# Graph network, stacked windowed LSTM and top-1 mixture of experts

A Trainium2 kernel in raw Bass, and a series of changes to it. Each change is traced through the code, then its result is given.

The kernel walks the batch in groups of four and overlaps the groups: the graph part (G) of group i + 1, the LSTM of group i, and the expert part of group i - 1, whose second half ends as T for group i - 2. Each body has 11 steps, with an LSTM step in each where group i exists, and in each step every engine but sync walks the same slot of `FILL` for the other stages. The tensor engine multiplies float32 data as high and low parts into four gate banks, three fill banks and one accumulator bank; the scalar and vector engines empty them, GpSimd normalizes and stores, and the sync engine loads. Semaphores alone order the engines. `ready` and `drained` count units per group in `UNIT` order, 8 for G and 13 for an expert half, and T shares its counters with B.

## The inputs

The reference program's inputs, by name, type and shape:

~~~text
x: float32 [32, 256, 128]
adj: float32 [256, 256]
L0_gnn_Wg0: float32 [128, 128]
L0_gnn_bg0: float32 [128]
L0_gnn_Wg1: float32 [128, 128]
L0_gnn_bg1: float32 [128]
L0_gnn_Wih: float32 [4, 512, 128]
L0_gnn_Whh: float32 [4, 512, 128]
L0_gnn_bih: float32 [4, 512]
L0_gnn_bhh: float32 [4, 512]
L0_ffn_router_w: float32 [32, 128]
L0_ffn_router_b: float32 [32]
L0_ffn_W1: float32 [32, 128, 32]
L0_ffn_b1: float32 [32, 32]
L0_ffn_W2: float32 [32, 32, 128]
L0_ffn_b2: float32 [32, 128]
~~~

## The kernel

This version passes the check below.

~~~python
from contextlib import ExitStack
import concourse.bass as bass
from concourse import mybir
F32 = mybir.dt.float32
F32R = mybir.dt.float32r
BF16 = mybir.dt.bfloat16
ALU = mybir.AluOpType
ACT = mybir.ActivationFunctionType
AX = mybir.AxisListType
P = 128
GB = 4
HALF = 512
EPS = 1e-5
UNPICKED = -1e30
I_, F_, G_, O_ = 0, 1, 2, 3
def lstm_steps(max_p):
    steps = [(1, 0, 0), (1, 0, 1)]
    for p in range(2, max_p + 1):
        steps += [(p, s, None) for s in range(p)]
    return steps
def gates_of(s):
    return (I_, G_, O_) if s == 0 else (I_, G_, F_, O_)
STEPS = lstm_steps(4)
NSTEP = len(STEPS)
TILE = {}
for _n, (_p, _s, _c) in enumerate(STEPS):
    for _q in gates_of(_s):
        TILE[_n, _q] = len(TILE)
NTILE = len(TILE)
def tile_before(n, gate):
    for m in range(n - 1, -1, -1):
        if (m, gate) in TILE:
            return 0, TILE[m, gate]
    return 1, max(t for (m, q), t in TILE.items() if q == gate)
STAGE_GROUP = {"G": 1, "A": -1, "B": -1, "T": -2}
FILL = [
    "Gs T:m3 A:t Gf",
    "T:m4 T:m5 T:m6",
    "A:x T:m7",
    "A:l T:f G:y0 A:o T:e G:y1 B:t A:m0",
    "G:w0 A:m1",
    "B:x G:w1 A:m2 A:m3",
    "B:l A:m4 G:z0 A:m5 B:o",
    "A:m6 G:z1",
    "A:m7 G:a0",
    "A:f G:a1 B:m0 A:e",
    "B:m1 B:m2",
]
FILL = [[(u[0], u.replace(":", "")[1:]) for u in slot.split()] for slot in FILL]
assert max(n for n, slot in enumerate(FILL) for u in slot if u[0] == "T") <= \
    min(n for n, slot in enumerate(FILL) for u in slot if u[0] == "B")
NEQ = 8
GNN_UNITS = ["y0", "y1", "w0", "w1", "z0", "z1", "a0", "a1"]
EXP_UNITS = ["t", "x", "l", "o"] + [f"m{k}" for k in range(NEQ)] + ["e"]
UNIT = {"G": {u: n for n, u in enumerate(GNN_UNITS)}}
UNIT["A"] = UNIT["B"] = UNIT["T"] = {u: n for n, u in enumerate(EXP_UNITS)}
NGNN, NEXP = len(GNN_UNITS), len(EXP_UNITS)
def bank_of(stage, unit):
    return 1 + int(unit[1]) % 2 if unit[0] == "m" else 0
FLAT = [(st, u) for slot in FILL for st, u in slot if u in UNIT[st]]
def bank_before(stage, unit, present):
    at = FLAT.index((stage, unit))
    for back in range(3):
        for st, u in reversed(FLAT[:at] if back == 0 else FLAT):
            if bank_of(st, u) == bank_of(stage, unit) and present(st, back):
                return st, u, back
    return None
SETUP = ["adj", "bm0", "wg0", "wg1", "bias"] + [f"ih{p}" for p in range(4)] + \
        [f"hh{p}" for p in range(1, 4)] + ["router", "w1", "w2", "b2"]
SETUP_AT = {name: n + 1 for n, name in enumerate(SETUP)}
SETUP_PE = ["adj", "bm0", "bias"] + [f"ih{p}" for p in range(4)] + [f"hh{p}" for p in range(1, 4)]
SETUP_PE_AT = {name: n + 1 for n, name in enumerate(SETUP_PE)}
SETUP_ACT = ["adj", "wg0", "wg1"] + [f"ih{p}" for p in range(4)] + [f"hh{p}" for p in range(1, 4)] + \
            ["router", "w1", "w2"]
SETUP_ACT_AT = {name: n + 1 for n, name in enumerate(SETUP_ACT)}
def gnn_lstm_moe(nc, x, adj, Wg0, bg0, Wg1, bg1, Wih, Whh, bih, bhh, router_w, router_b, W1, b1, W2, b2, out):
    B, T, D = x.shape
    NG = B // GB
    TOK = GB * T
    KT = T // P
    TILES = TOK // P
    E, _, HE = W1.shape
    EQ = E * HE // P
    EPT = P // HE
    MP = Wih.shape[0]
    assert D == P and KT == 2 and TILES == 8 and EQ == 8 and MP == 4 and TOK == 2 * HALF and E == 32
    ctx = ExitStack()
    with ctx:
        def sb(name, shape, dt=F32):
            return ctx.enter_context(nc.sbuf_tensor(name, shape, dt))
        def sem(name):
            return ctx.enter_context(nc.semaphore(name))
        ident = sb("ident", [P, P])
        ident16 = sb("ident16", [P, P], BF16)
        ones_r = sb("ones_r", [P, P], F32R)
        adjT_hi, adjT_lo = (sb(f"adjT_{v}", [P, KT, T], F32R) for v in ("hi", "lo"))
        wg_hi, wg_lo = (sb(f"wg_{v}", [P, 2, P], F32R) for v in ("hi", "lo"))
        wih_hi, wih_lo = (sb(f"wih_{v}", [P, MP, 4 * P], F32R) for v in ("hi", "lo"))
        whh_hi, whh_lo = (sb(f"whh_{v}", [P, MP - 1, 4 * P], F32R) for v in ("hi", "lo"))
        w1_hi, w1_lo = (sb(f"w1_{v}", [P, E * HE], F32R) for v in ("hi", "lo"))
        w2_hi, w2_lo = (sb(f"w2_{v}", [P, EQ, P], F32R) for v in ("hi", "lo"))
        rT_hi, rT_lo = (sb(f"rT_{v}", [P, E], F32R) for v in ("hi", "lo"))
        wg_raw = sb("wg_raw", [P, 2, P])
        adj_raw = sb("adj_raw", [P, KT, T])
        r_raw = sb("r_raw", [E, P])
        b_raw = sb("b_raw", [4 * MP, 2, P])
        bsum = sb("bsum", [4 * MP, P])
        rb = sb("rb", [P, E])
        bg0col = sb("bg0col", [P, 1])
        bg1row = sb("bg1row", [P, P])
        bm0 = sb("bm0", [P, T])
        gbias = sb("gbias", [P, 4 * MP])
        b1_raw = sb("b1_raw", [3 * E, HE])
        b2_raw = sb("b2_raw", [3 * E, P])
        b1_rest = sb("b1_rest", [3 * E, 2, HE])
        b2_rest = sb("b2_rest", [3 * E, 2, P])
        b1_part = sb("b1_part", [3 * E, 3, HE], BF16)
        b2_part = sb("b2_part", [3 * E, 3, P], BF16)
        b1_sel = sb("b1_sel", [3 * E, EQ, EPT, HE], BF16)
        b2_sel = sb("b2_sel", [3 * E, P], BF16)
        rank = sb("rank", [P, E])
        half_neg = sb("half_neg", [P, TILES])
        pause = sb("pause", [P, 1])
        pool_pause = sb("pool_pause", [P, 1])
        x_nat = sb("x_nat", [P, TILES, P])
        HT = TILES // 2
        st1 = sb("st1", [P, TILES, 6])
        mv1 = sb("mv1", [P, TILES, 2])
        ve1 = sb("ve1", [P, TILES])
        rs1 = sb("rs1", [P, TILES])
        xn = sb("xn", [P, TILES, P])
        xn_hi, xn_lo = (sb(f"xn_{v}", [P, TILES, P], F32R) for v in ("hi", "lo"))
        yz_hi, yz_lo = (sb(f"yz_{v}", [P, 2, HALF], F32R) for v in ("hi", "lo"))
        gf = sb("gf", [P, 2, HALF])
        h1_hi, h1_lo = (sb(f"h1_{v}", [P, 2, HALF], F32R) for v in ("hi", "lo"))
        hin_hi, hin_lo = (sb(f"hin_{v}", [P, TOK], F32R) for v in ("hi", "lo"))
        hb_hi, hb_lo = (sb(f"hb_{v}", [P, T, GB], F32R) for v in ("hi", "lo"))
        gact = sb("gact", [P, 2, 4, HALF])
        cell = sb("cell", [P, HALF])
        ig = sb("ig", [P, HALF])
        fc = sb("fc", [P, HALF])
        tc = sb("tc", [P, HALF])
        hf = sb("hf", [P, HALF])
        hs_hi, hs_lo = (sb(f"hs_{v}", [P, HALF], F32R) for v in ("hi", "lo"))
        hfull = sb("hfull", [P, GB, T])
        x_res = sb("x_res", [P, TILES, P])
        x2 = sb("x2", [P, TILES, P])
        st2 = sb("st2", [P, TILES, 6])
        mv2 = sb("mv2", [P, TILES, 2])
        ve2 = sb("ve2", [P, TILES])
        rs2 = sb("rs2", [P, TILES])
        xn2 = sb("xn2", [P, TILES, P])
        xT_hi, xT_lo = (sb(f"xT_{v}", [P, TOK], F32R) for v in ("hi", "lo"))
        lg = sb("lg", [P, TILES, E])
        lmax = sb("lmax", [P, TILES, 1])
        cand = sb("cand", [P, TILES, E])
        best = sb("best", [P, TILES, 1])
        oh3 = sb("oh3", [P, TILES, 3 * E], BF16)
        ohT = sb("ohT", [3 * E, TOK], BF16)
        hm_hi, hm_lo = (sb(f"hm_{v}", [P, 2, HALF], F32R) for v in ("hi", "lo"))
        orel = sb("orel", [P, HALF])
        obuf = sb("obuf", [P, TILES, P])
        wih_raw = gact[:, 0, :, :].rearrange("p q (r c) -> p (q r) c", c=P)
        whh_raw = gact[:, 1, :, :].rearrange("p q (r c) -> p (q r) c", c=P)
        w1_raw = obuf[:, :, :].rearrange("p a b -> p (a b)")
        w2_raw = xn2
        gate_ps = [ctx.enter_context(nc.psum_tensor(f"gate_ps{q}", [P, HALF], F32)) for q in range(4)]
        fill_ps = [ctx.enter_context(nc.psum_tensor(f"fill_ps{q}", [P, HALF], F32)) for q in range(3)]
        acc_ps = ctx.enter_context(nc.psum_tensor("acc_ps", [P, HALF], F32))
        adj_loaded, w_loaded = sem("adj_loaded"), sem("w_loaded")
        xnat_loaded, xres_loaded = sem("xnat_loaded"), sem("xres_loaded")
        const_made = sem("const_made")
        b1_split = sem("b1_split")
        b1_sel_made = sem("b1_sel_made")
        setup_pe, setup_hi, setup_done = sem("setup_pe"), sem("setup_hi"), sem("setup_done")
        dve_tmp = sem("dve_tmp")
        ln1_stat, ln1_aggr, ln1_var, ln1_rstd = sem("ln1_stat"), sem("ln1_aggr"), sem("ln1_var"), sem("ln1_rstd")
        ln1_read, ln1_hi, xn_ready = sem("ln1_read"), sem("ln1_hi"), sem("xn_ready")
        gnn_biased, gnn_hi = sem("gnn_biased"), sem("gnn_hi")
        gate_ready, gate_done = sem("gate_ready"), sem("gate_done")
        prod_ready, cell_ready, tanh_ready = sem("prod_ready"), sem("cell_ready"), sem("tanh_ready")
        hf_ready, h_hi_ready, h_lo_ready = sem("hf_ready"), sem("h_hi_ready"), sem("h_lo_ready")
        hfull_ready = sem("hfull_ready")
        def by_half(name):
            a, b = sem(name + "_a"), sem(name + "_b")
            return {"A": a, "B": b, "T": b}
        ready, drained = by_half("ready"), by_half("drained")
        ready["G"], drained["G"] = sem("ready_g"), sem("drained_g")
        ln2_stat, ln2_aggr, ln2_var, ln2_rstd = by_half("ln2_stat"), by_half("ln2_aggr"), by_half("ln2_var"), by_half("ln2_rstd")
        xn2_ready, xT_hi_ready, oh_step = by_half("xn2_ready"), by_half("xT_hi_ready"), by_half("oh_step")
        hm_hi_ready, w2_used = by_half("hm_hi_ready"), by_half("w2_used")
        acc_ready, orel_ready = by_half("acc_ready"), by_half("orel_ready")
        stored = by_half("stored")
        x_v = x.rearrange("(n b) (k s) d -> n s (b k) d", b=GB, s=P)
        out_v = out.rearrange("(n b) (k s) d -> n s (b k) d", b=GB, s=P)
        def columns(n):
            p, s, chunk = STEPS[n]
            return HALF if p == 1 else (T // p) * GB
        def tokens(hi_or_lo, n, last=False):
            p, s, chunk = STEPS[n]
            if p == 1:
                v = hi_or_lo if last is False else hi_or_lo[:, :, :].rearrange("p t b -> p (t b)")
                return v[:, chunk * HALF:(chunk + 1) * HALF]
            a = p - 1 if last else s
            return hi_or_lo[:, a:a + p * (T // p - 1) + 1:p, :]
        def as_tokens(flat, n):
            return flat if STEPS[n][0] == 1 else flat.rearrange("p (t b) -> p t b", b=GB)
        def is_last(n):
            p, s, _ = STEPS[n]
            return s == p - 1
        def wait(eng, s, g, per_group, value):
            if isinstance(g, int):
                if per_group * g + value > 0:
                    eng.wait_ge(s, per_group * g + value)
            else:
                eng.wait_ge(s, g * per_group + value)
        def per_group(stage):
            return NGNN if stage == "G" else NEXP
        def is_ready(eng, stage, g, unit):
            wait(eng, ready[stage], g, per_group(stage), UNIT[stage][unit] + 1)
        def is_drained(eng, stage, g, unit):
            wait(eng, drained[stage], g, per_group(stage), UNIT[stage][unit] + 1)
        def x2_is_taken(eng, g):
            if not (isinstance(g, int) and g < 0):
                is_drained(eng, "A", g, "t")
                is_drained(eng, "B", g, "t")
        def exists(stage, i):
            return not isinstance(i, int) or 0 <= i + STAGE_GROUP[stage] < NG
        def bank_is_free(eng, i, stage, unit):
            at = bank_before(stage, unit, lambda st, back: exists(st, i - back))
            if at is not None:
                st, u, back = at
                is_drained(eng, st, i - back + STAGE_GROUP[st], u)
        def fill(slot, i, do):
            for stage, unit in FILL[slot]:
                if exists(stage, i):
                    do(i, stage, i + STAGE_GROUP[stage], unit)
        def half_of(stage):
            return 0 if stage == "A" else 1
        block = ctx.enter_context(nc.Block())
        def run(eng, body):
            for i in range(-1, 3):
                body(i)
            with eng.Fori(3, NG - 1) as i:
                body(i)
            for i in range(NG - 1, NG + 2):
                body(i)
        def has_lstm(i):
            return not isinstance(i, int) or 0 <= i < NG
        @block.sync
        def _(sp):
            sp.dma_start(adj_raw[:, :, :], adj.rearrange("(k t) s -> t k s", t=P)).then_inc(adj_loaded, 16)
            sp.dma_start(x_nat[:, :, :], x_v[0]).then_inc(xnat_loaded, 16)
            loads = [
                (wg_raw[:, 0, :], Wg0), (wg_raw[:, 1, :], Wg1),
                (bg0col[:, :], bg0.rearrange("(h a) -> h a", a=1)),
                (bg1row[:, :], bg1.partition_broadcast(P)),
                (b_raw[:, 0, :], bih.rearrange("p (q h) -> (p q) h", h=P)),
                (b_raw[:, 1, :], bhh.rearrange("p (q h) -> (p q) h", h=P)),
                (wih_raw, Wih.rearrange("p (q a) h -> a (p q) h", a=P)),
                (whh_raw, Whh.rearrange("p (q a) h -> a (p q) h", a=P)),
                (r_raw[:, :], router_w), (rb[:, :], router_b.partition_broadcast(P)),
                (w1_raw.rearrange("p (e h) -> p e h", h=HE), W1.rearrange("e d h -> d e h")),
                (w2_raw[:, :, :], W2.rearrange("(q e) h d -> (e h) q d", e=EPT)),
            ]
            loads += [(b1_raw[E * r:E * r + E, :], b1) for r in range(3)]
            loads += [(b2_raw[E * r:E * r + E, :], b2) for r in range(3)]
            for dst, src in loads:
                sp.dma_start(dst, src).then_inc(w_loaded, 16)
            assert len(loads) == N_LOADS
            def body(i):
                if exists("G", i) and not (isinstance(i, int) and i == -1):
                    wait(sp, ln1_read, i + 1, 1, 0)
                    sp.dma_start(x_nat[:, :, :], x_v[i + 1]).then_inc(xnat_loaded, 16)
                if exists("A", i):
                    x2_is_taken(sp, i - 2)
                    sp.dma_start(x_res[:, :, :], x_v[i - 1]).then_inc(xres_loaded, 16)
            run(sp, body)
        @block.gpsimd
        def _(pool):
            nc.gpsimd.memset(ident[:, :], 0.0).then_inc(const_made, 1)
            nc.gpsimd.memset(ident16[:, :], 0.0).then_inc(const_made, 1)
            nc.gpsimd.memset(ones_r[:, :].bitcast(F32), 1.0).then_inc(const_made, 1)
            nc.gpsimd.memset(half_neg[:, :], -0.5).then_inc(const_made, 1)
            nc.gpsimd.iota(rank[:, :], pattern=[[-1, E]], base=E, channel_multiplier=0,
                           allow_small_or_imprecise_dtypes=True).then_inc(const_made, 1)
            pool.wait_ge(const_made, 5)
            for m in (ident, ident16):
                nc.gpsimd.affine_select(out=m[:, :], in_=m[:, :], compare_op=ALU.not_equal, fill=1.0, base=0,
                                        pattern=[[-1, P]], channel_multiplier=1).then_inc(const_made, 1)
            def scale(g, src, mv, ve, rs, dst, a, b, var, rstd, done):
                wait(pool, var, g, 1, 1)
                nc.gpsimd.tensor_tensor(rs[:, a:b], ve[:, a:b], half_neg[:, a:b], ALU.pow).then_inc(rstd, 1)
                wait(pool, rstd, g, 1, 1)
                nc.gpsimd.tensor_tensor(pool_pause[:, :], half_neg[:, 0:1], half_neg[:, 0:1], ALU.add)
                for j in range(a, b):
                    last = nc.gpsimd.tensor_scalar(dst[:, j, :], src[:, j, :], mv[:, j, 0:1], rs[:, j:j + 1],
                                                   ALU.subtract, ALU.mult)
                last.then_inc(done, 1)
            def unit(i, stage, g, u):
                if (stage, u) == ("G", "s"):
                    wait(pool, drained["G"], g, NGNN, 0)
                    scale(g, x_nat, mv1, ve1, rs1, xn, 0, TILES, ln1_var, ln1_rstd, ln1_read)
                elif (stage, u) == ("G", "f"):
                    wait(pool, ln1_hi, g, 1, 1)
                    nc.gpsimd.tensor_tensor(xn_lo[:, :, :], xn[:, :, :], xn_hi[:, :, :].bitcast(F32), ALU.subtract)\
                        .then_inc(xn_ready, 1)
                elif stage in "AB" and u == "t":
                    a = half_of(stage) * HT
                    scale(g, x2, mv2, ve2, rs2, xn2, a, a + HT, ln2_var[stage], ln2_rstd[stage], xn2_ready[stage])
                elif stage in "ABT" and u == "e":
                    is_drained(pool, stage, g, "e")
                    a = half_of(stage) * HT
                    pool.dma_start(out_v[g][:, a:a + HT, :], obuf[:, a:a + HT, :]).then_inc(stored[stage], 16)
            def whole_h(g):
                wait(pool, h_lo_ready, g, NSTEP, NSTEP)
                if not (isinstance(g, int) and g == 0):
                    is_ready(pool, "A", g - 1, "t")
                    is_ready(pool, "B", g - 1, "t")
                o = hfull[:, :, :].rearrange("p b t -> p t b")
                nc.gpsimd.tensor_tensor(o, hb_hi[:, :, :].bitcast(F32), hb_lo[:, :, :].bitcast(F32), ALU.add)\
                    .then_inc(hfull_ready, 1)
            def selector():
                pool.wait_ge(b1_split, 1)
                pool.wait_ge(xn_ready, 1)
                for r in range(3):
                    if r > 0:
                        pool.wait_ge(b1_sel_made, r)
                    src = b1_part[E * r:E * r + E, r, :].unsqueeze(1).to_broadcast([E, E, HE])
                    nc.gpsimd.affine_select(
                        out=b1_sel[E * r:E * r + E, :, :, :].rearrange("p q e h -> p (q e) h"), in_=src,
                        compare_op=ALU.is_equal, fill=UNPICKED if r == 0 else 0.0, base=0,
                        pattern=[[-1, E], [0, HE]], channel_multiplier=1).then_inc(b1_sel_made, 1)
                pool.wait_ge(b1_sel_made, 3)
            def body(i):
                for n in range(NSTEP):
                    fill(n, i, unit)
                if has_lstm(i):
                    whole_h(i)
                if isinstance(i, int) and i == -1:
                    selector()
            run(pool, body)
            for stage in "AB":
                pool.wait_ge(stored[stage], 16 * NG)
        @block.tensor
        def _(pe):
            def three(o, w_hi, w_lo, r_hi, r_lo, start, stop):
                nc.tensor.matmul(o, w_hi, r_hi, start=start, stop=False)
                nc.tensor.matmul(o, w_lo, r_hi, start=False, stop=False)
                return nc.tensor.matmul(o, w_hi, r_lo, start=False, stop=stop)
            pe.wait_ge(const_made, 7)
            pe.wait_ge(adj_loaded, 16)
            for k in range(KT):
                for t in range(KT):
                    mm = nc.tensor.transpose(fill_ps[0][:, k * T + t * P:k * T + t * P + P],
                                             adj_raw[:, t, k * P:k * P + P], ident[:, :])
            mm.then_inc(setup_pe, 1)
            pe.wait_ge(setup_done, SETUP_AT["adj"])
            for k in range(KT):
                nc.tensor.matmul(fill_ps[1][:, 0:T], ones_r[:, :], adjT_hi[:, k, :], start=(k == 0), stop=False)
                mm = nc.tensor.matmul(fill_ps[1][:, 0:T], ones_r[:, :], adjT_lo[:, k, :], start=False, stop=(k == KT - 1))
            mm.then_inc(setup_pe, 1)
            pe.wait_ge(w_loaded, 16 * N_LOADS)
            pe.wait_ge(dve_tmp, 1)
            nc.tensor.transpose(fill_ps[2][:, 0:E], r_raw[:, :], ident[0:E, 0:E])
            nc.tensor.transpose(fill_ps[2][:, E:E + 4 * MP], bsum[:, :], ident[0:4 * MP, 0:4 * MP])\
                .then_inc(setup_pe, 1)
            for n, name in enumerate(SETUP_PE[3:]):
                raw, p = (wih_raw, int(name[2])) if name[0] == "i" else (whh_raw, int(name[2]))
                if n >= 4:
                    pe.wait_ge(setup_done, SETUP_AT[SETUP_PE[3 + n - 4]])
                for q in range(4):
                    mm = nc.tensor.transpose(gate_ps[n % 4][:, q * P:q * P + P], raw[:, 4 * p + q, :], ident[:, :])
                mm.then_inc(setup_pe, 1)
            def gnn(i, g, unit):
                kind, u = unit[0], int(unit[1])
                bank_is_free(pe, i, "G", unit)
                if kind == "y":
                    wait(pe, xn_ready, g, 1, 1)
                    for bb in range(2):
                        o = fill_ps[0][:, bb * T:bb * T + T]
                        for k in range(KT):
                            j = (2 * u + bb) * KT + k
                            mm = three(o, xn_hi[:, j, :], xn_lo[:, j, :], adjT_hi[:, k, :], adjT_lo[:, k, :],
                                       k == 0, k == KT - 1)
                elif kind == "w":
                    is_drained(pe, "G", g, f"y{u}")
                    mm = three(fill_ps[0][:, :], wg_hi[:, 0, :], wg_lo[:, 0, :], yz_hi[:, u, :], yz_lo[:, u, :], True, True)
                elif kind == "z":
                    is_drained(pe, "G", g, f"w{u}")
                    for j in range(2 * KT):
                        c = slice(j * P, j * P + P)
                        mm = three(fill_ps[0][:, c], h1_hi[:, u, c], h1_lo[:, u, c], wg_hi[:, 1, :], wg_lo[:, 1, :],
                                   True, True)
                else:
                    is_drained(pe, "G", g, f"z{u}")
                    for bb in range(2):
                        o = fill_ps[0][:, bb * T:bb * T + T]
                        for k in range(KT):
                            c = slice((bb * KT + k) * P, (bb * KT + k) * P + P)
                            mm = three(o, yz_hi[:, u, c], yz_lo[:, u, c], adjT_hi[:, k, :], adjT_lo[:, k, :],
                                       k == 0, k == KT - 1)
                mm.then_inc(ready["G"], 1)
            def gates_x(g, n):
                p, s, _ = STEPS[n]
                N = columns(n)
                if p == 1:
                    is_drained(pe, "G", g, "a1")
                    r_hi, r_lo = tokens(hin_hi, n), tokens(hin_lo, n)
                else:
                    r_hi, r_lo = tokens(hb_hi, n), tokens(hb_lo, n)
                    if s == 0:
                        wait(pe, h_lo_ready, g, NSTEP, n)
                for q in gates_of(s):
                    back, t = tile_before(n, q)
                    wait(pe, gate_done, g, NTILE, t + 1 - back * NTILE)
                    c = slice(q * P, q * P + P)
                    mm = three(as_tokens(gate_ps[q][:, 0:N], n), wih_hi[:, p - 1, c], wih_lo[:, p - 1, c],
                               r_hi, r_lo, True, s == 0)
                    if s == 0:
                        mm.then_inc(gate_ready, 1)
            def gates_h(g, n):
                p, s, _ = STEPS[n]
                N = columns(n)
                wait(pe, h_hi_ready, g, NSTEP, n)
                for q in gates_of(s):
                    c = slice(q * P, q * P + P)
                    nc.tensor.matmul(gate_ps[q][:, 0:N], whh_hi[:, p - 2, c], hs_hi[:, 0:N], start=False, stop=False)
                    nc.tensor.matmul(gate_ps[q][:, 0:N], whh_lo[:, p - 2, c], hs_hi[:, 0:N], start=False, stop=False)
                wait(pe, h_lo_ready, g, NSTEP, n)
                for q in gates_of(s):
                    nc.tensor.matmul(gate_ps[q][:, 0:N], whh_hi[:, p - 2, q * P:q * P + P], hs_lo[:, 0:N],
                                     start=False, stop=True).then_inc(gate_ready, 1)
            def second_product(stage, g, q):
                if q == 0:
                    if stage == "A":
                        if not (isinstance(g, int) and g == 0):
                            wait(pe, orel_ready["B"], g, 1, 0)
                    else:
                        wait(pe, orel_ready["A"], g, 1, 1)
                is_drained(pe, stage, g, f"m{q}")
                return three(acc_ps[:, :], w2_hi[:, q, :], w2_lo[:, q, :], hm_hi[:, q % 2, :], hm_lo[:, q % 2, :],
                             q == 0, False).then_inc(w2_used[stage], 1)
            def expert(i, stage, g, unit):
                h = half_of(stage)
                o = fill_ps[bank_of(stage, unit)]
                c = slice(h * HALF, h * HALF + HALF)
                if unit == "f":
                    second_product(stage, g, EQ - 1)
                    nc.tensor.matmul(acc_ps[:, :], b2_sel[:, :], ohT[:, c], start=False, stop=True)\
                        .then_inc(acc_ready[stage], 1)
                    return
                bank_is_free(pe, i, stage, unit)
                if unit == "t":
                    wait(pe, hfull_ready, g, 1, 1)
                    cols = hfull[:, :, :].rearrange("p b t -> p (b t)")
                    for j in range(HT):
                        at = (HT * h + j) * P
                        mm = nc.tensor.transpose(o[:, j * P:j * P + P], cols[:, at:at + P], ident[:, :])
                elif unit == "x":
                    wait(pe, xn2_ready[stage], g, 1, 1)
                    for j in range(HT):
                        mm = nc.tensor.transpose(o[:, j * P:j * P + P], xn2[:, HT * h + j, :], ident[:, :])
                elif unit == "l":
                    is_drained(pe, stage, g, "x")
                    for j in range(HT):
                        t = slice(h * HALF + j * P, h * HALF + j * P + P)
                        mm = three(o[:, j * E:j * E + E], xT_hi[:, t], xT_lo[:, t], rT_hi[:, :], rT_lo[:, :], True, True)
                elif unit == "o":
                    wait(pe, oh_step[stage], g, 7, 7)
                    o16 = o[:, :].bitcast(BF16)
                    for j in range(HT):
                        mm = nc.tensor.transpose(o16[0:3 * E, j * P:j * P + P], oh3[:, HT * h + j, :], ident16[:, :])
                elif unit[0] == "m":
                    q = int(unit[1])
                    if q == 0:
                        is_drained(pe, stage, g, "o")
                    nc.tensor.matmul(o[:, :], b1_sel[:, q, :, :].rearrange("p e h -> p (e h)"), ohT[:, c],
                                     start=True, stop=False)
                    mm = three(o[:, :], w1_hi[:, q * P:q * P + P], w1_lo[:, q * P:q * P + P], xT_hi[:, c], xT_lo[:, c],
                               False, True)
                else:
                    wait(pe, orel_ready[stage], g, 1, 1)
                    for j in range(HT):
                        mm = nc.tensor.transpose(o[:, j * P:j * P + P], orel[:, j * P:j * P + P], ident[:, :])
                mm.then_inc(ready[stage], 1)
                if unit[0] == "m" and unit != "m0":
                    second_product(stage, g, int(unit[1]) - 1)
            def unit(i, stage, g, u):
                if stage != "G":
                    expert(i, stage, g, u)
                elif u in UNIT["G"]:
                    gnn(i, g, u)
            pe.wait_ge(setup_done, SETUP_AT["wg1"])
            def body(i):
                for n in range(NSTEP):
                    if has_lstm(i):
                        if STEPS[n][1] == 0:
                            gates_x(i, n)
                        else:
                            gates_h(i, n)
                        if n + 1 < NSTEP and STEPS[n + 1][1] > 0:
                            gates_x(i, n + 1)
                    fill(n, i, unit)
                if isinstance(i, int) and i == -1:
                    pe.wait_ge(setup_done, SETUP_AT["b2"])
                    pe.wait_ge(b1_sel_made, 3)
            run(pe, body)
        @block.scalar
        def _(act):
            def hi_of(dst, src):
                return nc.scalar.copy(dst, src)
            act.wait_ge(setup_pe, SETUP_PE_AT["adj"])
            hi_of(adjT_hi[:, :, :].rearrange("p k t -> p (k t)"), fill_ps[0][:, :]).then_inc(setup_hi, 1)
            act.wait_ge(w_loaded, 16 * N_LOADS)
            for n in range(2):
                hi_of(wg_hi[:, n, :], wg_raw[:, n, :]).then_inc(setup_hi, 1)
            for n, name in enumerate(SETUP_PE[3:]):
                act.wait_ge(setup_pe, SETUP_PE_AT[name])
                dst = wih_hi[:, n, :] if n < 4 else whh_hi[:, n - 4, :]
                hi_of(dst, gate_ps[n % 4][:, :]).then_inc(setup_hi, 1)
            act.wait_ge(setup_pe, SETUP_PE_AT["bias"])
            hi_of(rT_hi[:, :], fill_ps[2][:, 0:E]).then_inc(setup_hi, 1)
            hi_of(w1_hi[:, :], w1_raw).then_inc(setup_hi, 1)
            hi_of(w2_hi[:, :, :], w2_raw[:, :, :]).then_inc(setup_hi, 1)
            def gnn(g, unit):
                if unit == "s":
                    return
                if unit == "f":
                    wait(act, ln1_read, g, 1, 1)
                    hi_of(xn_hi[:, :, :], xn[:, :, :]).then_inc(ln1_hi, 1)
                    return
                kind, u, n = unit[0], int(unit[1]), UNIT["G"][unit]
                if kind in "wz":
                    wait(act, gnn_biased, g, 4, n - 1)
                    if kind == "w":
                        a = nc.scalar.activation(h1_hi[:, u, :], gf[:, u, :], ACT.Relu)
                    else:
                        a = hi_of(yz_hi[:, u, :], gf[:, u, :])
                else:
                    is_ready(act, "G", g, unit)
                    if kind == "y":
                        a = hi_of(yz_hi[:, u, :], fill_ps[0][:, :])
                    else:
                        o = hin_hi[:, :].rearrange("p (t b) -> p b t", b=GB)[:, 2 * u:2 * u + 2, :]
                        a = nc.scalar.activation(o, fill_ps[0][:, :].rearrange("p (b t) -> p b t", b=2), ACT.Relu)
                a.then_inc(gnn_hi, 1)
            def lstm(g, n):
                p, s, _ = STEPS[n]
                N = columns(n)
                if n == 0:
                    wait(act, h_hi_ready, g, NSTEP, 0)
                for q in gates_of(s):
                    wait(act, gate_ready, g, NTILE, TILE[n, q] + 1)
                    nc.scalar.activation(gact[:, n % 2, q, 0:N], gate_ps[q][:, 0:N], ACT.Tanh if q == G_ else ACT.Sigmoid,
                                         bias=gbias[:, 4 * (p - 1) + q:4 * (p - 1) + q + 1]).then_inc(gate_done, 1)
                wait(act, cell_ready, g, NSTEP, n + 1)
                nc.scalar.activation(tc[:, 0:N], cell[:, 0:N], ACT.Tanh).then_inc(tanh_ready, 1)
            def expert(stage, g, unit):
                h = half_of(stage)
                c = slice(h * HALF, h * HALF + HALF)
                o = fill_ps[bank_of(stage, unit)]
                if unit == "x":
                    is_ready(act, stage, g, unit)
                    hi_of(xT_hi[:, c], o[:, :]).then_inc(xT_hi_ready[stage], 1)
                elif unit == "o":
                    is_ready(act, stage, g, unit)
                    nc.scalar.copy(ohT[:, c], o[:, :].bitcast(BF16)[0:3 * E, 0:HALF]).then_inc(drained[stage], 1)
                elif unit[0] == "m":
                    q = int(unit[1])
                    if q > 1:
                        wait(act, w2_used[stage], g, EQ, q - 1)
                    is_ready(act, stage, g, unit)
                    nc.scalar.activation(hm_hi[:, q % 2, :], o[:, :], ACT.Relu).then_inc(hm_hi_ready[stage], 1)
                elif unit == "f":
                    wait(act, acc_ready[stage], g, 1, 1)
                    nc.scalar.activation(orel[:, :], acc_ps[:, :], ACT.Relu).then_inc(orel_ready[stage], 1)
            def unit(i, stage, g, u):
                if stage == "G":
                    gnn(g, u)
                else:
                    expert(stage, g, u)
            def body(i):
                for n in range(NSTEP):
                    if has_lstm(i):
                        lstm(i, n)
                    fill(n, i, unit)
                if isinstance(i, int) and i == -1:
                    act.wait_ge(setup_done, SETUP_AT["bias"])
            run(act, body)
        @block.vector
        def _(dve):
            links = [0]
            def link(ins):
                links[0] += 1
                ins.then_inc(dve_tmp, 1)
                dve.wait_ge(dve_tmp, links[0])
            def lo_of(dst, src, hi, op0=ALU.max, scalar=None):
                if scalar is None:
                    return nc.vector.tensor_tensor(dst, src, hi.bitcast(F32), ALU.subtract)
                return nc.vector.scalar_tensor_tensor(out=dst, in0=src, scalar=scalar, in1=hi.bitcast(F32), op0=op0,
                                                      op1=ALU.subtract)
            def statistics(g, src, st, mv, ve, a, b, stat, aggr, var):
                for j in range(a, b):
                    last = nc.vector.bn_stats(st[:, j, :], src[:, j, :])
                last.then_inc(stat, 1)
                wait(dve, stat, g, 1, 1)
                nc.vector.memset(pause[:, :], 0.0)
                for j in range(a, b):
                    last = nc.vector.bn_aggr(mv[:, j, :], st[:, j, :])
                last.then_inc(aggr, 1)
                wait(dve, aggr, g, 1, 1)
                nc.vector.tensor_scalar(ve[:, a:b], mv[:, a:b, 1], EPS, None, ALU.add).then_inc(var, 1)
            def gnn(g, unit):
                if unit == "f":
                    return
                if unit == "s":
                    wait(dve, xnat_loaded, g, 16, 16)
                    wait(dve, ln1_read, g, 1, 0)
                    statistics(g, x_nat, st1, mv1, ve1, 0, TILES, ln1_stat, ln1_aggr, ln1_var)
                    return
                kind, u, n = unit[0], int(unit[1]), UNIT["G"][unit]
                o = fill_ps[0]
                if kind in "wz":
                    is_ready(dve, "G", g, unit)
                    if kind == "w":
                        bias, shape = bm0[:, :], [P, 2, T]
                    else:
                        bias, shape = bg1row[:, :], [P, 2 * KT, P]
                    view = lambda v: v.rearrange("p (a b) -> p a b", a=shape[1])
                    nc.vector.tensor_tensor(view(gf[:, u, :]), view(o[:, :]), bias.unsqueeze(1).to_broadcast(shape),
                                            ALU.add).then_inc(gnn_biased, 1)
                    wait(dve, gnn_hi, g, NGNN, n + 1)
                    if kind == "w":
                        a = lo_of(h1_lo[:, u, :], gf[:, u, :], h1_hi[:, u, :], scalar=0.0)
                    else:
                        a = lo_of(yz_lo[:, u, :], gf[:, u, :], yz_hi[:, u, :])
                else:
                    wait(dve, gnn_hi, g, NGNN, n + 1)
                    if kind == "y":
                        a = lo_of(yz_lo[:, u, :], o[:, :], yz_hi[:, u, :])
                    else:
                        tb = lambda v: v[:, :].rearrange("p (t b) -> p b t", b=GB)[:, 2 * u:2 * u + 2, :]
                        a = lo_of(tb(hin_lo), o[:, :].rearrange("p (b t) -> p b t", b=2), tb(hin_hi), scalar=0.0)
                a.then_inc(drained["G"], 1)
            def lstm(g, n):
                p, s, _ = STEPS[n]
                N = columns(n)
                gate = lambda q: gact[:, n % 2, q, 0:N]
                done = lambda q: wait(dve, gate_done, g, NTILE, TILE[n, q] + 1)
                done(G_)
                if s == 0:
                    nc.vector.tensor_tensor(cell[:, 0:N], gate(I_), gate(G_), ALU.mult).then_inc(cell_ready, 1)
                else:
                    nc.vector.tensor_tensor(ig[:, 0:N], gate(I_), gate(G_), ALU.mult).then_inc(prod_ready, 1)
                    done(F_)
                    nc.vector.tensor_tensor(fc[:, 0:N], gate(F_), cell[:, 0:N], ALU.mult).then_inc(prod_ready, 1)
                    later = [m for m in range(NSTEP) if STEPS[m][1] > 0]
                    wait(dve, prod_ready, g, 2 * len(later), 2 * later.index(n) + 2)
                    nc.vector.tensor_tensor(cell[:, 0:N], ig[:, 0:N], fc[:, 0:N], ALU.add).then_inc(cell_ready, 1)
                done(O_)
                wait(dve, tanh_ready, g, NSTEP, n + 1)
                if n == 0:
                    wait(dve, hfull_ready, g, 1, 0)
                nc.vector.tensor_tensor(hf[:, 0:N], gate(O_), tc[:, 0:N], ALU.mult).then_inc(hf_ready, 1)
                wait(dve, hf_ready, g, NSTEP, n + 1)
                if is_last(n):
                    hi, lo = tokens(hb_hi, n, last=True), tokens(hb_lo, n, last=True)
                    src = as_tokens(hf[:, 0:N], n)
                else:
                    hi, lo, src = hs_hi[:, 0:N], hs_lo[:, 0:N], hf[:, 0:N]
                nc.vector.tensor_copy(hi, src).then_inc(h_hi_ready, 1)
                wait(dve, h_hi_ready, g, NSTEP, n + 1)
                lo_of(lo, src, hi).then_inc(h_lo_ready, 1)
            def expert(stage, g, unit):
                h = half_of(stage)
                a, b = h * HT, h * HT + HT
                c = slice(h * HALF, h * HALF + HALF)
                o = fill_ps[bank_of(stage, unit)]
                by_tile = o[:, :].rearrange("p (a b) -> p a b", b=P)
                if unit == "t":
                    wait(dve, xres_loaded, g, 16, 16)
                    is_ready(dve, stage, g, unit)
                    nc.vector.tensor_tensor(x2[:, a:b, :], by_tile, x_res[:, a:b, :], ALU.add).then_inc(drained[stage], 1)
                    is_drained(dve, stage, g, unit)
                    wait(dve, xn2_ready[stage], g, 1, 0)
                    statistics(g, x2, st2, mv2, ve2, a, b, ln2_stat[stage], ln2_aggr[stage], ln2_var[stage])
                elif unit == "x":
                    wait(dve, xT_hi_ready[stage], g, 1, 1)
                    lo_of(xT_lo[:, c], o[:, :], xT_hi[:, c]).then_inc(drained[stage], 1)
                elif unit == "l":
                    is_ready(dve, stage, g, unit)
                    full = [P, HT, E]
                    L, C, M, X = lg[:, a:b, :], cand[:, a:b, :], lmax[:, a:b, :], best[:, a:b, :]
                    logits = o[:, 0:HT * E].rearrange("p (a b) -> p a b", b=E)
                    step = lambda ins: ins.then_inc(oh_step[stage], 1)
                    nc.vector.tensor_tensor(L, logits, rb[:, :].unsqueeze(1).to_broadcast(full), ALU.add)\
                        .then_inc(drained[stage], 1)
                    is_drained(dve, stage, g, unit)
                    step(nc.vector.tensor_reduce(M[:, :, 0], L, AX.X, ALU.max))
                    wait(dve, oh_step[stage], g, 7, 1)
                    step(nc.vector.tensor_tensor(C, L, M.to_broadcast(full), ALU.is_ge))
                    wait(dve, oh_step[stage], g, 7, 2)
                    step(nc.vector.tensor_tensor(C, C, rank[:, :].unsqueeze(1).to_broadcast(full), ALU.mult))
                    wait(dve, oh_step[stage], g, 7, 3)
                    step(nc.vector.tensor_reduce(X[:, :, 0], C, AX.X, ALU.max))
                    wait(dve, oh_step[stage], g, 7, 4)
                    for r in range(3):
                        step(nc.vector.tensor_tensor(oh3[:, a:b, r * E:r * E + E], C, X.to_broadcast(full), ALU.is_equal))
                elif unit[0] == "m":
                    q = int(unit[1])
                    wait(dve, hm_hi_ready[stage], g, EQ, q + 1)
                    lo_of(hm_lo[:, q % 2, :], o[:, :], hm_hi[:, q % 2, :], scalar=0.0).then_inc(drained[stage], 1)
                elif unit == "e":
                    is_ready(dve, stage, g, unit)
                    wait(dve, stored[stage], g, 16, 0)
                    nc.vector.tensor_tensor(obuf[:, a:b, :], by_tile, x2[:, a:b, :], ALU.add).then_inc(drained[stage], 1)
            def unit(i, stage, g, u):
                if stage == "G":
                    gnn(g, u)
                else:
                    expert(stage, g, u)
            dve.wait_ge(setup_hi, SETUP_ACT_AT["adj"])
            lo_of(adjT_lo[:, :, :].rearrange("p k t -> p (k t)"), fill_ps[0][:, :],
                  adjT_hi[:, :, :].rearrange("p k t -> p (k t)")).then_inc(setup_done, 1)
            dve.wait_ge(w_loaded, 16 * N_LOADS)
            link(nc.vector.tensor_tensor(bsum[:, :], b_raw[:, 0, :], b_raw[:, 1, :], ALU.add))
            dve.wait_ge(setup_pe, SETUP_PE_AT["bm0"])
            nc.vector.tensor_scalar(bm0[:, :], fill_ps[1][:, 0:T], bg0col[:, 0:1], None, ALU.mult).then_inc(setup_done, 1)
            for n in range(2):
                dve.wait_ge(setup_hi, SETUP_ACT_AT[f"wg{n}"])
                lo_of(wg_lo[:, n, :], wg_raw[:, n, :], wg_hi[:, n, :]).then_inc(setup_done, 1)
            dve.wait_ge(setup_pe, SETUP_PE_AT["bias"])
            nc.vector.tensor_copy(gbias[:, :], fill_ps[2][:, E:E + 4 * MP]).then_inc(setup_done, 1)
            for n, name in enumerate(SETUP_PE[3:]):
                dve.wait_ge(setup_hi, SETUP_ACT_AT[name])
                hi, lo = (wih_hi[:, n, :], wih_lo[:, n, :]) if n < 4 else (whh_hi[:, n - 4, :], whh_lo[:, n - 4, :])
                lo_of(lo, gate_ps[n % 4][:, :], hi).then_inc(setup_done, 1)
            dve.wait_ge(setup_hi, SETUP_ACT_AT["router"])
            lo_of(rT_lo[:, :], fill_ps[2][:, 0:E], rT_hi[:, :]).then_inc(setup_done, 1)
            dve.wait_ge(setup_hi, SETUP_ACT_AT["w1"])
            lo_of(w1_lo[:, :], w1_raw, w1_hi[:, :]).then_inc(setup_done, 1)
            dve.wait_ge(setup_hi, SETUP_ACT_AT["w2"])
            lo_of(w2_lo[:, :, :], w2_raw[:, :, :], w2_hi[:, :, :]).then_inc(setup_done, 1)
            for raw, rest, part in ((b1_raw, b1_rest, b1_part), (b2_raw, b2_rest, b2_part)):
                src = raw[:, :]
                for r in range(3):
                    link(nc.vector.tensor_copy(part[:, r, :], src))
                    if r < 2:
                        link(nc.vector.tensor_tensor(rest[:, r, :], src, part[:, r, :], ALU.subtract))
                        src = rest[:, r, :]
                if raw is b1_raw:
                    nc.vector.engine_nop().then_inc(b1_split, 1)
            for r in range(3):
                a = nc.vector.tensor_copy(b2_sel[E * r:E * r + E, :], b2_part[E * r:E * r + E, r, :])
            a.then_inc(setup_done, 1)
            def body(i):
                for n in range(NSTEP):
                    if has_lstm(i):
                        lstm(i, n)
                    fill(n, i, unit)
            run(dve, body)
N_LOADS = 18
_INS = ["x", "adj", "L0_gnn_Wg0", "L0_gnn_bg0", "L0_gnn_Wg1", "L0_gnn_bg1", "L0_gnn_Wih", "L0_gnn_Whh", "L0_gnn_bih",
        "L0_gnn_bhh", "L0_ffn_router_w", "L0_ffn_router_b", "L0_ffn_W1", "L0_ffn_b1", "L0_ffn_W2", "L0_ffn_b2"]
def kernel(**inputs):
    import numpy as _np
    import concourse.bacc as _bacc
    from concourse import mybir as _mybir
    from concourse.bass_utils import run_bass_kernel_spmd as _run
    nc = _bacc.Bacc("TRN2", target_bir_lowering=False, num_devices=1)
    arrays, args = {}, []
    for name in _INS:
        a = _np.ascontiguousarray(inputs[name])
        arrays[f"in_{name}_dram"] = a
        args.append(nc.dram_tensor(f"in_{name}_dram", a.shape, _mybir.dt.from_np(a.dtype), kind="ExternalInput").ap())
    shape = arrays["in_x_dram"].shape
    args.append(nc.dram_tensor("out_0_dram", shape, _mybir.dt.float32, kind="ExternalOutput").ap())
    gnn_lstm_moe(nc, *args)
    r = _run(nc, [arrays], core_ids=[0])
    return r.results[0]["out_0_dram"]
~~~

## The check

Each version is built for the chip and then run in the instruction-level simulator with its race detector on. The run must end, and the outputs must be finite and agree with the reference within bounds. A version can fail by a data race (a PSUM bank conflict among them), a semaphore race, a deadlock, NaN or inf, wrong values, a read of memory that it has not written, or a refusal by the build. The simulator fills memory that was never written with NaN and refuses most reads of bytes that still belong to an earlier tile.

## Change 1, to the kernel above

~~~diff
--- before.py
+++ after.py
@@ -34,21 +34,21 @@
     return 1, max(t for (m, q), t in TILE.items() if q == gate)
 STAGE_GROUP = {"G": 1, "A": -1, "B": -1, "T": -2}
 FILL = [
-    "Gs T:m3 A:t Gf",
-    "T:m4 T:m5 T:m6",
-    "A:x T:m7",
-    "A:l T:f G:y0 A:o T:e G:y1 B:t A:m0",
-    "G:w0 A:m1",
-    "B:x G:w1 A:m2 A:m3",
-    "B:l A:m4 G:z0 A:m5 B:o",
-    "A:m6 G:z1",
-    "A:m7 G:a0",
-    "A:f G:a1 B:m0 A:e",
-    "B:m1 B:m2",
+    "T:m1 A:t G:s T:m2",
+    "T:m3 A:n T:m4 G:c T:m5",
+    "T:m6 A:x G:f T:m7",
+    "A:l T:f G:y0 A:o T:e B:t G:y1 A:m0",
+    "A:m1 B:n G:w0",
+    "A:m2 B:x A:m3",
+    "A:m4 G:w1 B:l A:m5",
+    "G:z0 A:m6 B:o",
+    "A:m7 G:z1",
+    "A:f G:a0 A:e",
+    "G:a1 B:m0",
 ]
 FILL = [[(u[0], u.replace(":", "")[1:]) for u in slot.split()] for slot in FILL]
-assert max(n for n, slot in enumerate(FILL) for u in slot if u[0] == "T") <= \
-    min(n for n, slot in enumerate(FILL) for u in slot if u[0] == "B")
+_ORDER = [u[0] for slot in FILL for u in slot if u[0] in "TB"]
+assert _ORDER == sorted(_ORDER, reverse=True)
 NEQ = 8
 GNN_UNITS = ["y0", "y1", "w0", "w1", "z0", "z1", "a0", "a1"]
 EXP_UNITS = ["t", "x", "l", "o"] + [f"m{k}" for k in range(NEQ)] + ["e"]
~~~

The change reorders FILL, adds units named "n" and "c" to it, and replaces the slot-level assert on T and B by one on their listed order. Two things are to be checked: whether each engine's gnn and expert code gives "n" and "c" a valid path, and whether the T and B units raise the shared ready and drained counters in UNIT order.

`EXP_UNITS` holds 13 names: t, x, l, o, m0 to m7 and e. `FLAT` keeps a unit only `if u in UNIT[st]`, so A's "n" and G's "c" stay out of it. GpSimd's `unit` lets both fall through, and the tensor engine skips "c" by `elif u in UNIT["G"]`. For "n" it calls `expert`, which returns early only for "f" and then runs `bank_is_free(pe, i, stage, unit)`, and so `at = FLAT.index((stage, unit))`. A's group 0 first exists in body i = 1, where slot 1 lists "A:n". Looking up the absent pair raises while the program is being written.

"c" is a second fault: the scalar and vector `gnn` evaluate `int(unit[1])` on a one-letter name. Those blocks stand after the tensor block, so the lookup is met first.

T lists m1 to m7, f and e, and B:t follows T:e in slot 3. B raises 5 counts and T 8, together 13 in `UNIT` order. The counters hold, but the build stops.

Verdict: the build refuses it.

Result: the version was refused by the build.

~~~text
ValueError: ('A', 'n') is not in list
  line 491, in unit: expert(i, stage, g, u)
  line 453, in expert: bank_is_free(pe, i, stage, unit)
  line 230, in bank_is_free: at = bank_before(stage, unit, lambda st, back: exists(st, i - back))
  line 62, in bank_before: at = FLAT.index((stage, unit))
~~~

## Change 2, to the kernel above

~~~diff
--- before.py
+++ after.py
@@ -47,8 +47,6 @@
     "B:m1 B:m2",
 ]
 FILL = [[(u[0], u.replace(":", "")[1:]) for u in slot.split()] for slot in FILL]
-assert max(n for n, slot in enumerate(FILL) for u in slot if u[0] == "T") <= \
-    min(n for n, slot in enumerate(FILL) for u in slot if u[0] == "B")
 NEQ = 8
 GNN_UNITS = ["y0", "y1", "w0", "w1", "z0", "z1", "a0", "a1"]
 EXP_UNITS = ["t", "x", "l", "o"] + [f"m{k}" for k in range(NEQ)] + ["e"]
@@ -121,7 +119,6 @@
         rank = sb("rank", [P, E])
         half_neg = sb("half_neg", [P, TILES])
         pause = sb("pause", [P, 1])
-        pool_pause = sb("pool_pause", [P, 1])
         x_nat = sb("x_nat", [P, TILES, P])
         HT = TILES // 2
         st1 = sb("st1", [P, TILES, 6])
@@ -292,7 +289,6 @@
                 wait(pool, var, g, 1, 1)
                 nc.gpsimd.tensor_tensor(rs[:, a:b], ve[:, a:b], half_neg[:, a:b], ALU.pow).then_inc(rstd, 1)
                 wait(pool, rstd, g, 1, 1)
-                nc.gpsimd.tensor_tensor(pool_pause[:, :], half_neg[:, 0:1], half_neg[:, 0:1], ALU.add)
                 for j in range(a, b):
                     last = nc.gpsimd.tensor_scalar(dst[:, j, :], src[:, j, :], mv[:, j, 0:1], rs[:, j:j + 1],
                                                    ALU.subtract, ALU.mult)
~~~

The change removes the assert on T and B slots, the pool_pause buffer, and the GpSimd add that wrote it between the wait on rstd and the scaling loop. Two things are to be checked: whether the wait on rstd alone makes rs visible to each tensor_scalar in scale, and whether FILL itself keeps every T unit ahead of every B unit.

In `scale` the pow writes `rs[:, a:b]` with `.then_inc(rstd, 1)`, then comes `wait(pool, rstd, g, 1, 1)`, then the `tensor_scalar` loop that reads `rs[:, j:j + 1]`. Each rstd semaphore rises once per group, so g + 1 means group g's pow. The Trainium skill's page GPSIMD Engine Reference says that completion means the data has landed in SBUF, and that a wait on the producer's semaphore orders the Q7 cores. The deleted add read `half_neg` and wrote `pool_pause`, which no other instruction names. The wait alone makes `rs` visible.

T's last unit is T:e in slot 3, "A:l T:f G:y0 A:o T:e G:y1 B:t A:m0", and B's first is B:t, two places later. Every engine but sync walks `FILL` in this order. B raises 7 counts per group (t, x, l, o, m0 to m2) and T the other 6 (m3 to m7, e). In body i, T:e brings the shared counters to 13(i - 1) and B:t makes them 13(i - 1) + 1, the values waited for.

Verdict: it passes the check.

Result: the version passed the check.

## Change 3, on top of change 2

This one passes the check and is taken as given; a later change starts from it.

~~~diff
--- before.py
+++ after.py
@@ -34,19 +34,21 @@
     return 1, max(t for (m, q), t in TILE.items() if q == gate)
 STAGE_GROUP = {"G": 1, "A": -1, "B": -1, "T": -2}
 FILL = [
-    "Gs T:m3 A:t Gf",
-    "T:m4 T:m5 T:m6",
-    "A:x T:m7",
-    "A:l T:f G:y0 A:o T:e G:y1 B:t A:m0",
-    "G:w0 A:m1",
-    "B:x G:w1 A:m2 A:m3",
-    "B:l A:m4 G:z0 A:m5 B:o",
-    "A:m6 G:z1",
-    "A:m7 G:a0",
-    "A:f G:a1 B:m0 A:e",
-    "B:m1 B:m2",
+    "T:m1 A:t G:s T:m2",
+    "T:m3 A:n T:m4 G:c T:m5",
+    "T:m6 A:x G:f T:m7",
+    "A:l T:f G:y0 A:o T:e B:t G:y1 A:m0",
+    "A:m1 B:n G:w0",
+    "A:m2 B:x A:m3",
+    "A:m4 G:w1 B:l A:m5",
+    "G:z0 A:m6 B:o",
+    "A:m7 G:z1",
+    "A:f G:a0 A:e",
+    "G:a1 B:m0",
 ]
 FILL = [[(u[0], u.replace(":", "")[1:]) for u in slot.split()] for slot in FILL]
+_ORDER = [u[0] for slot in FILL for u in slot if u[0] in "TB"]
+assert _ORDER == sorted(_ORDER, reverse=True)
 NEQ = 8
 GNN_UNITS = ["y0", "y1", "w0", "w1", "z0", "z1", "a0", "a1"]
 EXP_UNITS = ["t", "x", "l", "o"] + [f"m{k}" for k in range(NEQ)] + ["e"]
@@ -119,12 +121,14 @@
         rank = sb("rank", [P, E])
         half_neg = sb("half_neg", [P, TILES])
         pause = sb("pause", [P, 1])
+        pool_pause = sb("pool_pause", [P, 1])
         x_nat = sb("x_nat", [P, TILES, P])
         HT = TILES // 2
         st1 = sb("st1", [P, TILES, 6])
         mv1 = sb("mv1", [P, TILES, 2])
         ve1 = sb("ve1", [P, TILES])
         rs1 = sb("rs1", [P, TILES])
+        mrs1 = sb("mrs1", [P, TILES])
         xn = sb("xn", [P, TILES, P])
         xn_hi, xn_lo = (sb(f"xn_{v}", [P, TILES, P], F32R) for v in ("hi", "lo"))
         yz_hi, yz_lo = (sb(f"yz_{v}", [P, 2, HALF], F32R) for v in ("hi", "lo"))
@@ -172,6 +176,7 @@
         setup_pe, setup_hi, setup_done = sem("setup_pe"), sem("setup_hi"), sem("setup_done")
         dve_tmp = sem("dve_tmp")
         ln1_stat, ln1_aggr, ln1_var, ln1_rstd = sem("ln1_stat"), sem("ln1_aggr"), sem("ln1_var"), sem("ln1_rstd")
+        ln1_shift = sem("ln1_shift")
         ln1_read, ln1_hi, xn_ready = sem("ln1_read"), sem("ln1_hi"), sem("xn_ready")
         gnn_biased, gnn_hi = sem("gnn_biased"), sem("gnn_hi")
         gate_ready, gate_done = sem("gate_ready"), sem("gate_done")
@@ -285,25 +290,19 @@
             for m in (ident, ident16):
                 nc.gpsimd.affine_select(out=m[:, :], in_=m[:, :], compare_op=ALU.not_equal, fill=1.0, base=0,
                                         pattern=[[-1, P]], channel_multiplier=1).then_inc(const_made, 1)
-            def scale(g, src, mv, ve, rs, dst, a, b, var, rstd, done):
+            def power(g, ve, rs, a, b, var, rstd):
                 wait(pool, var, g, 1, 1)
                 nc.gpsimd.tensor_tensor(rs[:, a:b], ve[:, a:b], half_neg[:, a:b], ALU.pow).then_inc(rstd, 1)
-                wait(pool, rstd, g, 1, 1)
-                for j in range(a, b):
-                    last = nc.gpsimd.tensor_scalar(dst[:, j, :], src[:, j, :], mv[:, j, 0:1], rs[:, j:j + 1],
-                                                   ALU.subtract, ALU.mult)
-                last.then_inc(done, 1)
             def unit(i, stage, g, u):
                 if (stage, u) == ("G", "s"):
-                    wait(pool, drained["G"], g, NGNN, 0)
-                    scale(g, x_nat, mv1, ve1, rs1, xn, 0, TILES, ln1_var, ln1_rstd, ln1_read)
+                    power(g, ve1, rs1, 0, TILES, ln1_var, ln1_rstd)
                 elif (stage, u) == ("G", "f"):
                     wait(pool, ln1_hi, g, 1, 1)
                     nc.gpsimd.tensor_tensor(xn_lo[:, :, :], xn[:, :, :], xn_hi[:, :, :].bitcast(F32), ALU.subtract)\
                         .then_inc(xn_ready, 1)
                 elif stage in "AB" and u == "t":
                     a = half_of(stage) * HT
-                    scale(g, x2, mv2, ve2, rs2, xn2, a, a + HT, ln2_var[stage], ln2_rstd[stage], xn2_ready[stage])
+                    power(g, ve2, rs2, a, a + HT, ln2_var[stage], ln2_rstd[stage])
                 elif stage in "ABT" and u == "e":
                     is_drained(pool, stage, g, "e")
                     a = half_of(stage) * HT
@@ -438,6 +437,8 @@
                 return three(acc_ps[:, :], w2_hi[:, q, :], w2_lo[:, q, :], hm_hi[:, q % 2, :], hm_lo[:, q % 2, :],
                              q == 0, False).then_inc(w2_used[stage], 1)
             def expert(i, stage, g, unit):
+                if unit == "n":
+                    return
                 h = half_of(stage)
                 o = fill_ps[bank_of(stage, unit)]
                 c = slice(h * HALF, h * HALF + HALF)
@@ -522,6 +523,15 @@
             def gnn(g, unit):
                 if unit == "s":
                     return
+                if unit == "c":
+                    if not (isinstance(g, int) and g == 0):
+                        is_drained(act, "G", g - 1, "y1")
+                    wait(act, ln1_shift, g, 1, 1)
+                    for j in range(TILES):
+                        a = nc.scalar.activation(xn[:, j, :], x_nat[:, j, :], ACT.Identity, bias=mrs1[:, j:j + 1],
+                                                 scale=rs1[:, j:j + 1])
+                    a.then_inc(ln1_read, 1)
+                    return
                 if unit == "f":
                     wait(act, ln1_read, g, 1, 1)
                     hi_of(xn_hi[:, :, :], xn[:, :, :]).then_inc(ln1_hi, 1)
@@ -610,6 +620,11 @@
             def gnn(g, unit):
                 if unit == "f":
                     return
+                if unit == "c":
+                    wait(dve, ln1_rstd, g, 1, 1)
+                    nc.vector.scalar_tensor_tensor(out=mrs1[:, :], in0=mv1[:, :, 0], scalar=-1.0, in1=rs1[:, :],
+                                                   op0=ALU.mult, op1=ALU.mult).then_inc(ln1_shift, 1)
+                    return
                 if unit == "s":
                     wait(dve, xnat_loaded, g, 16, 16)
                     wait(dve, ln1_read, g, 1, 0)
@@ -679,8 +694,13 @@
                     is_ready(dve, stage, g, unit)
                     nc.vector.tensor_tensor(x2[:, a:b, :], by_tile, x_res[:, a:b, :], ALU.add).then_inc(drained[stage], 1)
                     is_drained(dve, stage, g, unit)
-                    wait(dve, xn2_ready[stage], g, 1, 0)
                     statistics(g, x2, st2, mv2, ve2, a, b, ln2_stat[stage], ln2_aggr[stage], ln2_var[stage])
+                elif unit == "n":
+                    wait(dve, ln2_rstd[stage], g, 1, 1)
+                    for j in range(a, b):
+                        last = nc.vector.tensor_scalar(xn2[:, j, :], x2[:, j, :], mv2[:, j, 0:1], rs2[:, j:j + 1],
+                                                       ALU.subtract, ALU.mult)
+                    last.then_inc(xn2_ready[stage], 1)
                 elif unit == "x":
                     wait(dve, xT_hi_ready[stage], g, 1, 1)
                     lo_of(xT_lo[:, c], o[:, :], xT_hi[:, c]).then_inc(drained[stage], 1)
~~~

## Change 4, on top of change 2

~~~diff
--- before.py
+++ after.py
@@ -37,7 +37,7 @@
     "Gs T:m3 A:t Gf",
     "T:m4 T:m5 T:m6",
     "A:x T:m7",
-    "A:l T:f G:y0 A:o T:e G:y1 B:t A:m0",
+    "A:l G:y0 T:f B:t A:o G:y1 T:e A:m0",
     "G:w0 A:m1",
     "B:x G:w1 A:m2 A:m3",
     "B:l A:m4 G:z0 A:m5 B:o",
@@ -119,6 +119,7 @@
         rank = sb("rank", [P, E])
         half_neg = sb("half_neg", [P, TILES])
         pause = sb("pause", [P, 1])
+        pool_pause = sb("pool_pause", [P, 1])
         x_nat = sb("x_nat", [P, TILES, P])
         HT = TILES // 2
         st1 = sb("st1", [P, TILES, 6])
@@ -289,6 +290,7 @@
                 wait(pool, var, g, 1, 1)
                 nc.gpsimd.tensor_tensor(rs[:, a:b], ve[:, a:b], half_neg[:, a:b], ALU.pow).then_inc(rstd, 1)
                 wait(pool, rstd, g, 1, 1)
+                nc.gpsimd.tensor_tensor(pool_pause[:, :], half_neg[:, 0:1], half_neg[:, 0:1], ALU.add)
                 for j in range(a, b):
                     last = nc.gpsimd.tensor_scalar(dst[:, j, :], src[:, j, :], mv[:, j, 0:1], rs[:, j:j + 1],
                                                    ALU.subtract, ALU.mult)
~~~

The change reorders slot 3 of FILL, placing B:t ahead of T:e, and restores pool_pause with its GpSimd add in scale. Two things are to be checked: whether the second half of x2 holds the older group's values when T:e reads it, and whether the ready and drained counters that T shares with B rise in the order UNIT assigns.

`half_of("T")` is 1, so T:e adds tiles 4 to 7 of `x2` for group i - 2 into `obuf`, and B:t writes those tiles for group i - 1. The vector engine takes them in listed order, with B:t now first, so T:e would add the newer group's values. That is a fault, but B:t's write stands behind a wait that is not met.

B and T share `ready["B"]` and `drained["B"]`, 13 counts per group. In body i = 2, B of group 0 has given 7 counts and T:m3 to T:m7 give 5, so both stand at 12. The tensor engine's B:t of group 1 makes `ready["B"]` 13. Its next unit, A:o, uses bank 0 after B:t, and `bank_is_free` waits for `drained["B"]` 14. The vector engine, in B:t, waits for `ready["B"]` 14 before it drains. That count would come from T:e, which the tensor engine reaches only behind A:o. Each waits for the other, `drained["B"]` stays at 12, and the restored `pool_pause` add plays no part.

Verdict: it deadlocks.

Result: the version deadlocked.

~~~text
DeadlockException: Deadlock detected!
simulate(): machine quiescent with 24 timeline(s) still parked — deadlock:
  core 0 I-1528: parked on SemWait { wait: SyncWait { sync_type: semaphore, id: 132, ant_name: Some("drained_b"), wait_mode: sem_ge_imm, wait_value: Some(14), wait_reg: None }, receive_overhead_ns: 12 }
  core 0 I-234: parked on SemWait { wait: SyncWait { sync_type: semaphore, id: 140, ant_name: Some("ln2_var_b"), wait_mode: sem_ge_imm, wait_value: Some(2), wait_reg: None }, receive_overhead_ns: 35 }
  core 0 I-236: parked on DeviceAcquire { device: Engine { engine: Pool, component: WAIT_STAGE }, role: OTHER, parts: DeviceParts { mask: 65535, mode: 0 } }
  core 0 I-237: parked on DeviceAcquire { device: Engine { engine: Pool, component: WAIT_STAGE }, role: OTHER, parts: DeviceParts { mask: 65535, mode: 0 } }
[cut]
~~~

## Change 5, on top of change 2

~~~diff
--- before.py
+++ after.py
@@ -37,7 +37,7 @@
     "Gs T:m3 A:t Gf",
     "T:m4 T:m5 T:m6",
     "A:x T:m7",
-    "A:l T:f G:y0 A:o T:e G:y1 B:t A:m0",
+    "A:l G:y0 T:f B:t A:o G:y1 T:e A:m0",
     "G:w0 A:m1",
     "B:x G:w1 A:m2 A:m3",
     "B:l A:m4 G:z0 A:m5 B:o",
~~~

The change reorders the units in slot 3 of FILL, moving G:y0 ahead of T:f and B:t ahead of T:e. Two things are to be checked: whether each wait on ready or drained for B and T is met by the unit it names, and whether x2 keeps its second half until T:e has added it into obuf.

`is_ready` and `is_drained` expect 13g + `UNIT` + 1, and T raises B's counters. B of group 0 gives 7 counts in body i = 1. In body i = 2, T:m3 to T:m7 add 5, so `ready["B"]` and `drained["B"]` stand at 12; T:f adds to neither. B:t of group 1 is now listed before T:e of group 0. On the tensor engine it makes `ready["B"]` 13, the number meant for T:e.

The vector engine's B:t waits for `ready["B"]` 14. The tensor engine has moved on to A:o: in `FLAT` the unit before it in bank 0 is B:t, so `bank_is_free` waits for `drained["B"]` 14, while the count is 12. The vector engine would raise it only after its own wait, and the 14th `ready["B"]` belongs to T:e, behind A:o on the tensor engine. The circle is closed.

In `x2`, B:t writes tiles 4 to 7 and T:e reads them afterwards, so group 0's values would be lost. That second fault is not reached, because the write stands behind the blocked wait.

Verdict: it deadlocks.

Result: the version deadlocked.

~~~text
DeadlockException: Deadlock detected!
simulate(): machine quiescent with 23 timeline(s) still parked — deadlock:
  core 0 I-1513: parked on SemWait { wait: SyncWait { sync_type: semaphore, id: 132, ant_name: Some("drained_b"), wait_mode: sem_ge_imm, wait_value: Some(14), wait_reg: None }, receive_overhead_ns: 12 }
  core 0 I-227: parked on SemWait { wait: SyncWait { sync_type: semaphore, id: 140, ant_name: Some("ln2_var_b"), wait_mode: sem_ge_imm, wait_value: Some(2), wait_reg: None }, receive_overhead_ns: 35 }
  core 0 I-229: parked on DeviceAcquire { device: Engine { engine: Pool, component: WAIT_STAGE }, role: OTHER, parts: DeviceParts { mask: 65535, mode: 0 } }
  core 0 I-230: parked on DeviceAcquire { device: Engine { engine: Pool, component: WAIT_STAGE }, role: OTHER, parts: DeviceParts { mask: 65535, mode: 0 } }
[cut]
~~~

## Change 6, on top of change 3

~~~diff
--- before.py
+++ after.py
@@ -121,7 +121,6 @@
         rank = sb("rank", [P, E])
         half_neg = sb("half_neg", [P, TILES])
         pause = sb("pause", [P, 1])
-        pool_pause = sb("pool_pause", [P, 1])
         x_nat = sb("x_nat", [P, TILES, P])
         HT = TILES // 2
         st1 = sb("st1", [P, TILES, 6])
@@ -437,8 +436,6 @@
                 return three(acc_ps[:, :], w2_hi[:, q, :], w2_lo[:, q, :], hm_hi[:, q % 2, :], hm_lo[:, q % 2, :],
                              q == 0, False).then_inc(w2_used[stage], 1)
             def expert(i, stage, g, unit):
-                if unit == "n":
-                    return
                 h = half_of(stage)
                 o = fill_ps[bank_of(stage, unit)]
                 c = slice(h * HALF, h * HALF + HALF)
~~~

The change deletes the pool_pause buffer and the early return for unit "n" in the tensor engine's expert. Two things are to be checked: whether unit "n" passes correctly through bank_is_free and the rest of expert on the tensor engine, and whether no GpSimd instruction, those of power included, uses pool_pause.

The tensor engine's `unit` sends every unit outside G to `expert`. For "n", `bank_of` gives bank 0, `if unit == "f":` does not apply, and `bank_is_free(pe, i, stage, unit)` comes next. It calls `bank_before`, which starts with `at = FLAT.index((stage, unit))`. `FLAT` keeps only units found in `UNIT[st]`, and `UNIT["A"]` comes from the 13 names of `EXP_UNITS`, which hold no "n". A's group 0 first exists in body i = 1: slot 0 gives A:t, which is in `FLAT`, and slot 1 gives A:n, which is not. The lookup raises while instructions are still being written.

A second fault lies behind it: the final `else` would treat "n" as "e" and add a count to `ready["A"]`. `bank_is_free` stands in front of it.

In the version it starts from, `power` holds one wait and one pow on `ve`, `half_neg` and `rs`. No GpSimd line names `pool_pause`, so its deletion is clean. The build ends at "n".

Verdict: the build refuses it.

Result: the version was refused by the build.

~~~text
ValueError: ('A', 'n') is not in list
  line 485, in unit: expert(i, stage, g, u)
  line 447, in expert: bank_is_free(pe, i, stage, unit)
  line 231, in bank_is_free: at = bank_before(stage, unit, lambda st, back: exists(st, i - back))
  line 62, in bank_before: at = FLAT.index((stage, unit))
~~~
